# A change to a kernel

A Trainium2 kernel in raw Bass. Each change is traced through the code before it is run; then its result is given, and at the end why.

## The inputs

From the reference program:

~~~python
kernel_name = 'mk_perceiver_d1_seqx_r2_e246e9'
~~~

The reference program's inputs, by name, type and shape:

~~~text
x: float32 [8, 64, 512]
ctx_1024: float32 [8, 1601, 512]
L0_xattn_Wq: float32 [512, 512]
L0_xattn_bq: float32 [512]
L0_xattn_Wk: float32 [512, 512]
L0_xattn_bk: float32 [512]
L0_xattn_Wv: float32 [512, 512]
L0_xattn_bv: float32 [512]
L0_xattn_Wo: float32 [512, 512]
L0_xattn_bo: float32 [512]
L0_attn_Wk: float32 [512, 64]
L0_attn_Wv: float32 [512, 64]
L0_attn_Wq: float32 [8, 512, 64]
L0_attn_Wp: float32 [512, 512]
L0_attn_bp: float32 [512]
L0_ffn_rW: float32 [512, 8]
L0_ffn_rb: float32 [8]
L0_ffn_W1: float32 [8, 512, 2048]
L0_ffn_b1: float32 [8, 2048]
L0_ffn_W2: float32 [8, 2048, 512]
L0_ffn_b2: float32 [8, 512]
L0_ffn_sW1: float32 [2, 512, 2048]
L0_ffn_sb1: float32 [2, 2048]
L0_ffn_sW2: float32 [2, 2048, 512]
L0_ffn_sb2: float32 [2, 512]
~~~

## The kernel

This version passes the check below. Parts that the changes do not touch are left out, as marked.

~~~python
from contextlib import ExitStack
import concourse.bass as bass
from concourse import mybir
F32 = mybir.dt.float32
F32R = mybir.dt.float32r
BF16 = mybir.dt.bfloat16
U32 = mybir.dt.uint32
I32 = mybir.dt.int32
ALU = mybir.AluOpType
ACT = mybir.ActivationFunctionType
AX = mybir.AxisListType
P = 128
D = 512
NB = 8
# ... lines 15 to 24 left out
NPART = NPT * NB
PER = 13
NCH = PER * NB
# ... lines 28 to 37 left out
def first(i):
    return PER * (i // NPT) + 2 * (i % NPT)
# ... lines 40 to 48 left out
def key_groups(slot):
    early, late = [], []
    for i in range(1, NPART):
        f = first(i - 1)
        if chunks_of(i - 1) == 2:
            early += [(i, 0)] * (slot == f) + [(i, 2)] * (slot == f + 1)
            late += [(i, 1)] * (slot == f) + [(i, 3)] * (slot == f + 1)
        else:
            early += [(i, 0)] * (slot == f) + [(i, 2)] * (slot == f + 1) + [(i, 3)] * (slot == f + 2)
            late += [(i, 1)] * (slot == f)
    return early, late
def ending(slot, lag):
    b, r = divmod(slot - (PER - 1) - lag, PER)
    return b if r == 0 and 0 <= b < NB else None
def finished(slot):
    out, den, nrm = [], [], []
    for b in range(NB):
        lag = slot - PER * b - (PER - 1)
        last = b == NB - 1
        if lag == 1:
            out += [(b, 0)] + [(b, 1)] * last
        if lag == 2 and not last:
            out.append((b, 1))
        if lag == (2 if last else 3):
            den.append(b)
            nrm += [(b, g) for g in range(4 if last else 2)]
        if lag == 4 and not last:
            nrm += [(b, 2), (b, 3)]
    return out, den, nrm
def slot_of(t, d):
    if t == 3:
        return NCH + 2 + LAST_TILE[d]
    if t == 2 and d >= 12:
        return NCH + d - 12
    return 2 * PER * t + 2 * PER + 5 + d
def tile(slot, d):
# ... lines 85 to 90 stand in the diff
        early, late = key_groups(n)
        for d, what in STEPS:
            if tile(n, d) is not None:
                uses.append(what[:1] + (tile(n, d),) + what[1:])
# ... lines 95 to 102 stand in the diff
    ctxs = [ctx0, ctx1, ctx2, ctx3, ctx4, ctx5]
    st = ExitStack()
    with st:
        def sb(name, shape, dt=F32):
            return st.enter_context(nc.sbuf_tensor(name, shape, dt))
        bank = [st.enter_context(nc.psum_tensor(f"bank{i}", [P, 512], F32)) for i in range(4)]
        po = st.enter_context(nc.psum_tensor("po", [P, 2048], F32))
        bank += [po[:, 512 * i:512 * i + 512] for i in range(4)]
        ident = sb("ident", [P, P])
        mask = sb("mask", [P, 64])
        iota8 = sb("iota8", [P, 8])
        epsb = sb("epsb", [P, 1])
        xres = sb("xres", [P, 4, D])
# ... lines 116 to 118 left out
        mv = sb("mv", [P, 4, 2])
        sd = sb("sd", [P, 4])
        rstd = sb("rstd", [P, 4])
# ... lines 122 to 137 left out
        xa = sb("xa", [P, D])
        xaT = sb("xaT", [P, 4, P])
# ... lines 140 to 143 left out
        rs = sb("rs", [P, 8])
        Q2 = oT = xa
        pT = xaT[:, :, :].rearrange("p c k -> p (c k)")
        smv = sm[:].rearrange("p (a s) -> p a s", s=64)
# ... lines 148 to 174 left out
        iotai = xa[:, 0:264].bitcast(I32)
# ... lines 176 to 209 left out
        wsh.append(sb("wsh1", [P, 2048], F32R))
        wsl.append(sb("wsl1", [P, 2048], F32R))
# ... lines 212 to 218 left out
        wsh.append(sb("wsh2", [P, 2048], F32R))
        wsl.append(sb("wsl2", [P, 2048], F32R))
# ... lines 221 to 223 left out
        xh, xl = (xAh, xBh), (xAl, xBl)
# ... lines 225 to 232 left out
        second = (sm, xa, bot, bpt)
        xrows = nc.dram_tensor("xrows", (4 * P, D), F32, kind="Internal").ap()
        table = nc.dram_tensor("table", (NBLK * P, 3), F32, kind="Internal").ap()
        yrows = nc.dram_tensor("yrows", (2 * 4 * P + NBLK * P, D), F32, kind="Internal").ap()
        names = (
            "wk_in wv_in wq_in wo_in aq_in ap_in x_in bk_in small_in ctx_in rows_in zero_in table_in tab_in even_in odd_in even_out odd_out yz_in y_in out_in "
            "k_pe v_pe s_pe p_pe d_pe wo_pe xt_pe q_pe xa_pe q2_pe kv_pe s2_pe pt_pe o_pe pr_pe t3_pe gate_pe pos_pe wt_pe tg_pe "
            "b2_pe hu_pe dn_pe ru_pe rd_pe sc_pe end_pe "
            "wkh_act wvh_act ch_act kh_act t_act vh_act ln_act ex_act qh_act out_act rstd_act xt_act q_act "
            "exp_act xh_act gap_act wT_act ge_act wh_act rg_act yh_act "
# ... lines 243 to 249 stand in the diff
        b1_in = [st.enter_context(nc.semaphore(f"b1_{k}_in")) for k in range(NBLK)]
        pj = [bank[0], bank[1]]
        uses = projections()
        use = {u: n for n, u in enumerate(uses)}
        scb = (bank[2], bank[3])
        three = ((0, 0), (0, 1), (1, 0))
        def unit_shared(s_, kind):
            return 2 * (s_ // 2) + kind
        def unit_routed(k, q, kind):
            return 32 + 8 * k + 4 * kind + q
        def unit_split(m):
            return m if m < 32 else unit_routed(*divmod(m - 32, 4), 1)
        def slot(n):
# ... lines 263 to 271 left out
            return pj[use["v", n] % 2][0:kn, :].rearrange("p (x e d) -> p e x d", x=8, e=2)
        def s_part(n, kn, l):
            return sa[0:kn, n % 2, :].rearrange("p (e x l q) -> p e x l q", e=2, x=8, l=2)[:, :, :, l, :]
        def t_read(n, kn):
            return tt[0:kn, n % 2, :].rearrange("p (x e q) -> p e x q", x=8, e=2)
        def gathered_rows(h, l, lo):
            j, e_ = divmod(h, 2)
            r0 = 64 * j + 32 * (1 - e_ if lo else e_)
            a = po[r0:r0 + 32, 1024 * e_:1024 * e_ + 1024].rearrange("p (g c) -> p g c", g=4)
            return a[:, :, 128 * j + 64 * l:128 * j + 64 * l + 64]
# ... lines 282 to 287 stand in the diff
                e.dma_start(ctxt[:, 0:4 * n], ctxs[i % NPT][i // NPT]).then_inc(s["ctx_in"], 16)
            e.dma_start(wkt, wk).then_inc(s["wk_in"], 16)
            load_ctx(0)
            e.dma_start(bkt[:], bk).then_inc(s["bk_in"], 16)
            e.dma_start(xres[:], x).then_inc(s["x_in"], 16)
            e.dma_start(wvt[:], wv).then_inc(s["wv_in"], 16)
            e.dma_start(wqt[:], wq).then_inc(s["wq_in"], 16)
            for dst, src in ((bqt[:], bq), (bvt[:], bv), (bot[:], bo), (bpt[:], abp), (rbt[:], rb), (rwt[:], rw),
# ... lines 296 to 302 stand in the diff
                        blank[:, :, :].rearrange("p k c -> p (k c)")).then_inc(s["zero_in"], 16)
            e.wait_ge(s["cl_dve"], 1)
            load_ctx(1)
            e.wait_ge(s["cl_pool"], 1)
            load_ctx(2)
            e.wait_ge(s["q_pe"], 4)
            e.dma_start(wot[:], wo).then_inc(s["wo_in"], 16)
            for n in range(NCH):
                for i in range(3, NPART):
                    if first(i - 2) - 2 == n:
                        e.wait_ge(s["cl_pool"], i - 1)
                        load_ctx(i)
                if n == 3:
                    e.wait_ge(s["k2_pool"], 1)
                    e.dma_start(yrows[0:8 * P, :].rearrange("(p a) (b c) -> p (a b) c", p=P, b=2),
                                K2[:, :, :].rearrange("p a k -> p (a k)").unsqueeze(1).to_broadcast([P, 16, 256])
                                ).then_inc(s["yz_in"], 16)
                t = tile(n, 0)
                if t is not None:
# ... lines 322 to 324 left out
                if t is not None:
# ... lines 326 to 328 left out
                if t is not None:
                    e.wait_ge(s["pr_pe"], t + 1)
                    e.dma_start(wot[:], wo).then_inc(s["wo_in"], 16)
                if tile(n, 12) is not None:
                    store_rows(tile(n, 12))
            def load_shared(n):
                e_, r = divmod(n % 16, 8)
                q, kind = divmod(r, 2)
                e.dma_start(ring[slot(n)][:], (w1, w2)[kind][8 + e_, q]).then_inc(ring_in[slot(n)], 16)
# ... lines 338 to 356 left out
            e.wait_ge(s["da_pool"], NCH)
# ... lines 358 to 373 left out
            def load_block(k):
                ex = e.value_load(kint[0:1, k:k + 1], min_val=0, max_val=7)
                e.dma_start(b1r[:, k, :], b1[ex]).then_inc(b1_in[k], 16)
                for kind in (0, 1):
                    for q in range(4):
                        n = unit_routed(k, q, kind)
                        wait_slot(n)
                        e.dma_start(ring[slot(n)][:], (w1, w2)[kind][ex, q]).then_inc(ring_in[slot(n)], 16)
# ... lines 382 to 394 left out
            for t in range(4):
                e.wait_ge(s["sum_dve"], t + 1)
                e.dma_start(out[t], xres[:, t, :]).then_inc(s["out_in"], 16)
            e.wait_ge(s["out_in"], 64)
        def pool(e):
            e.memset(ident[:], 0.0).then_inc(s["const_pool"], 1)
            e.wait_ge(s["const_pool"], 1)
            e.affine_select(out=ident[:], in_=ident[:], compare_op=ALU.not_equal, fill=1.0, base=0,
                            pattern=[[-1, P]], channel_multiplier=1).then_inc(s["const_pool"], 1)
            e.wait_ge(s["const_pool"], 2)
            e.memset(mask[:], 0.0).then_inc(s["mask_pool"], 1)
            e.wait_ge(s["mask_pool"], 1)
            e.affine_select(out=mask[0:64, :], in_=mask[0:64, :], compare_op=ALU.is_ge, fill=-1e30, base=0,
                            pattern=[[-1, 64]], channel_multiplier=1).then_inc(s["mask_pool"], 1)
            e.wait_ge(s["mask_pool"], 2)
            e.affine_select(out=mask[64:128, :], in_=mask[64:128, :], compare_op=ALU.is_ge, fill=-1e30, base=0,
                            pattern=[[-1, 64]], channel_multiplier=1).then_inc(s["mask_pool"], 1)
            e.wait_ge(s["mask_pool"], 3)
            e.memset(ones[:], 1.0).then_inc(s["iota_pool"], 1)
            e.wait_ge(s["iota_pool"], 1)
            e.memset(tri[:], 1.0).then_inc(s["iota_pool"], 1)
            e.wait_ge(s["iota_pool"], 2)
            e.affine_select(out=tri[:], in_=tri[:], compare_op=ALU.is_ge, fill=0.0, base=-1, pattern=[[1, P]],
                            channel_multiplier=-1).then_inc(s["iota_pool"], 1)
            e.wait_ge(s["iota_pool"], 3)
            e.iota(iotai[:, 0:P], pattern=[[1, P]], base=0, channel_multiplier=0).then_inc(s["iota_pool"], 1)
            e.wait_ge(s["iota_pool"], 4)
            e.iota(iotai[:, P:P + 120], pattern=[[1, 15], [0, 8]], base=0,
                   channel_multiplier=0).then_inc(s["iota_pool"], 1)
            e.wait_ge(s["iota_pool"], 5)
            e.iota(toki[:], pattern=[[P, 4]], base=0, channel_multiplier=1).then_inc(s["iota_pool"], 1)
            e.wait_ge(s["iota_pool"], 6)
            e.iota(iotai[:, 248:248 + NBLK], pattern=[[1, NBLK]], base=2 * 4 * P,
                   channel_multiplier=NBLK).then_inc(s["iota_pool"], 1)
            e.wait_ge(s["iota_pool"], 7)
            e.memset(qbh[:].bitcast(F32), 0.0).then_inc(s["qz_pool"], 1)
            e.wait_ge(s["qz_pool"], 1)
            e.memset(qbl[:].bitcast(F32), 0.0).then_inc(s["qz_pool"], 1)
            e.wait_ge(s["qz_pool"], 2)
            e.memset(sel[:], 0.0).then_inc(s["sel_pool"], 1)
            for h in range(4):
                e.wait_ge(s["sel_pool"], h + 1)
                e.memset(sel[:, h, 32 * h:32 * h + 32], 1.0).then_inc(s["sel_pool"], 1)
            def context_lo(i):
                src, hi, lo = ctx_views(i)
                e.wait_ge(s["ch_act"], i + 1)
                e.tensor_tensor(lo, src, hi.bitcast(F32), ALU.subtract).then_inc(s["cl_pool"], 1)
            def sums(n):
                kn, w, y = chunk(n)[2], n % 2, (n // PER) % 2
                e.wait_ge(s["sl_dve"], 2 * n + 2)
                if n:
                    e.wait_ge(s["da_pool"], n)
                if n % PER == 0:
                    if n >= 2 * PER:
                        e.wait_ge(s["d_pe"], n // PER - 1)
                    else:
                        e.wait_ge(s["q_pe"], 4)
                    e.tensor_copy(dacc[0:kn, y, :], tt[0:kn, w, :]).then_inc(s["da_pool"], 1)
                else:
# ... lines 454 to 471 stand in the diff
            e.wait_ge(s["rt_dve"], RT_PAY)
            e.wait_ge(s["zero_in"], 16)
            for n_ in range(2):
                for t in range(4):
                    e.indirect_dma_start(table, bass.IndirectOffsetOnAxis(ap=gsi[:, n_, t:t + 1], axis=0),
                                         pay[:, n_, t, :], None).then_inc(s["table_in"], 16)
            e.wait_ge(s["table_in"], 128)
            e.dma_start(tab[:], table.rearrange("(k p) c -> p k c", p=P)).then_inc(s["tab_in"], 16)
            blocks = e.value_load(kint[0:1, 15:16], min_val=0, max_val=NBLK)
            def fetch(k):
                if k == 0:
                    e.wait_ge(s["rt_dve"], RT_TAB)
                    e.wait_ge(s["rows_in"], 64)
# ... lines 485 to 507 left out
        def pe(e):
# ... lines 509 to 516 left out
            def keys(i, g):
# ... lines 518 to 520 left out
                if g == 0:
                    e.wait_ge(s["ch_act"], i + 1)
                    if i:
                        e.wait_ge(s["cl_pool"], i)
# ... lines 525 to 532 left out
            def values(n):
                i, k, kn = chunk(n)
                u = i % 2
                dst = take("v", n)
                if n == 0:
                    e.wait_ge(s["wvl_dve"], 1)
                for c in range(4):
                    for x_, (a, b) in enumerate(three):
                        m = e.matmul(dst[0:kn, :], (cxh, cxl)[a][:, u, c, k * P:k * P + kn], (wvh, wvl)[b][:, c, :],
                                     start=(c == 0 and x_ == 0), stop=(c == 3 and x_ == 2))
                m.then_inc(s["v_pe"], 1)
# ... lines 544 to 575 left out
            def denominators(b):
                dst = take("d", b)
                e.wait_ge(s["da_pool"], PER * b + PER)
                if b == 0:
                    e.wait_ge(s["sel_pool"], 5)
# ... lines 581 to 590 left out
                m.then_inc(s["wo_pe"], 1)
            def turn(t, dst):
                e.wait_ge(s["xn_dve"], t + 1)
                for c in range(4):
                    m = e.transpose(dst[:, c * P:(c + 1) * P], xn[:, t, c * P:(c + 1) * P], ident[:])
                m.then_inc(s["xt_pe"], 1)
            def gate(t):
                dst = take("g", t)
                e.wait_ge(s["proj_read"], use["t3", t] + 1)
                for c in range(4):
                    m = e.matmul(dst[:, 0:8], xaT[:, c, :], rwt[:, c, :], start=(c == 0), stop=(c == 3))
# ... lines 602 to 614 stand in the diff
            def self_queries(t):
                dst = take("q", t)
                e.wait_ge(s["proj_read"], use["turn", t] + 1)
                e.wait_ge(s["aq_in"], 16 * (t + 1))
                for h in range(4):
                    for c in range(4):
                        m = e.matmul(dst[:, P * h:P * h + P], wqt[:, c, P * h:P * h + P], xaT[:, c, :],
                                     start=(c == 0), stop=(c == 3))
                m.then_inc(s["q2_pe"], 1)
            def self_keys(t):
                dst = take("kv", t)
                if t == 0:
                    e.wait_ge(s["small_in"], 176)
                for c in range(4):
                    e.matmul(dst[:, 0:P], akt[:, c, :], xaT[:, c, :], start=(c == 0), stop=(c == 3))
                for c in range(4):
                    m = e.matmul(dst[:, P:2 * P], xaT[:, c, :], avt[:, c, :], start=(c == 0), stop=(c == 3))
                m.then_inc(s["kv_pe"], 1)
            def self_scores(t):
                dst = take("sc", t)[:].rearrange("p (r m b s) -> p r m b s", r=2, m=2, b=2)
                e.wait_ge(s["proj_read"], use["kv", t] + 1)
                for b in range(2):
                    for mp in range(2):
                        c0 = 256 * b + 128 * mp
                        m = e.matmul(dst[:, :, mp, b, :], Q2[:, c0:c0 + 128], K2[:, :, 64 * b:64 * b + 64],
                                     start=True, stop=True)
# ... lines 641 to 647 stand in the diff
            def attended(t, b):
                dst = take("o", t, b)
                r = slice(64 * b, 64 * b + 64)
                e.wait_ge(s["proj_read"], use["pt", t] + 1)
                e.matmul(dst[:], V2[r, :], pT[r, :], start=True, stop=True).then_inc(s["o_pe"], 1)
            def self_output(t):
                dst = take("pr", t)
                e.wait_ge(s["proj_read"], use["o", t, 1] + 1)
                e.wait_ge(s["ap_in"], 16 * (t + 1))
                for hp in range(4):
# ... lines 658 to 663 left out
            for n in range(2):
                values(n)
# ... lines 666 to 672 left out
                for c in range(4):
                    m = e.matmul(dst[:], wqt[:, c, g * P:(g + 1) * P], xT[:, c, :], start=(c == 0), stop=(c == 3))
                m.then_inc(s["q_pe"], 1)
            def shared_up(s_):
                p, r = divmod(s_, NSH)
                un = unit_shared(s_, 0)
                if s_ % 2 == 0:
                    e.wait_ge(s["wl_dve"], un + 1)
                if s_ >= 2:
                    e.wait_ge(s["ge_act"], s_ - 1)
# ... lines 683 to 689 stand in the diff
                    for c in range(4):
                        for w_, x_ in ((wsh, xh), (wsh, xl), (wsl, xh)):
                            m = e.matmul(dst, w_[un % 3][:, 512 * c + col:512 * c + col + 128], x_[p][:, c, :],
                                         start=(k_ == 0), stop=(k_ == 11))
                            k_ += 1
                m.then_inc(s["hu_pe"], 1)
            def shared_down(s_):
                p, r = divmod(s_, NSH)
                un = unit_shared(s_, 1)
                if s_ % 2 == 0:
                    e.wait_ge(s["wl_dve"], un + 1)
                e.wait_ge(s["hd_dve"], 2 * s_ + 2)
                if s_ == 0:
                    e.wait_ge(s["out_dve"], 8 * NB)
# ... lines 704 to 711 left out
            def positions():
                e.wait_ge(s["rt_dve"], RT_SEL8)
                e.wait_ge(s["proj_read"], len(uses))
# ... lines 715 to 743 left out
            for n in range(NSLOT):
                early, late = key_groups(n)
                if tile(n, 0) is not None:
                    output(tile(n, 0))
                if tile(n, 2) is not None:
                    turn_rows(tile(n, 2))
                if tile(n, 3) is not None:
                    self_queries(tile(n, 3))
                if tile(n, 4) is not None:
                    self_keys(tile(n, 4))
                if tile(n, 5) is not None:
                    self_scores(tile(n, 5))
                if tile(n, 8) is not None:
                    turn_attention(tile(n, 8))
                if tile(n, 9) is not None:
                    attended(tile(n, 9), 0)
                if tile(n, 10) is not None:
                    attended(tile(n, 10), 1)
                if tile(n, 11) is not None:
                    self_output(tile(n, 11))
                if tile(n, 13) is not None:
                    turn_third(tile(n, 13))
                if tile(n, 14) is not None:
                    gate(tile(n, 14))
                if n < NCH:
                    scores(n)
                for i, g in early:
                    keys(i, g)
                for b in finished(n)[1]:
                    denominators(b)
                if 1 <= n < NCH + 1 and (n - 1) % PER:
# ... lines 775 to 782 stand in the diff
                    shared_up(n - NCH)
                if n == ROUTE + 1:
                    positions()
                if n == ROUTE + 3:
                    turn_weights()
                if n == ROUTE + 11:
                    turn_fetched(0)
                if n > NCH:
                    shared_down(n - NCH - 1)
                if n == ROUTE + 5:
# ... lines 793 to 801 left out
            def routed(k):
                y = k % 2
                for q in range(4):
# ... lines 805 to 813 left out
                    e.wait_ge(ring_in[slot(un)], ring_value(un))
                    if q == 0:
                        e.wait_ge(s["xg_dve"], k + 1)
                    for jj in range(4):
                        for c in range(4):
                            m = e.matmul(bank[q % 2][:, P * jj:P * jj + P],
                                         ring[slot(un)][:, 512 * c + P * jj:512 * c + P * jj + P], xg[:, y, c, :],
# ... lines 821 to 849 left out
        def act(e):
            def context_hi(i):
# ... lines 852 to 855 left out
                if i >= 2:
                    e.wait_ge(s["k_pe"], 4 * (i - 2) + 4)
                    e.wait_ge(s["v_pe"], first(i - 2) + chunks_of(i - 2))
                e.copy(hi, src).then_inc(s["ch_act"], 1)
            def keys_hi(i, g):
# ... lines 861 to 864 left out
                if i >= 2 and g == 0:
                    e.wait_ge(s["s_pe"], 2 * (first(i - 2) + chunks_of(i - 2)))
# ... lines 867 to 874 left out
            def queries_hi(b, h):
                r = slice(32 * h, 32 * h + 32)
                if b == 0 and h == 0:
                    e.wait_ge(s["q_act"], 4)
                    e.wait_ge(s["qz_pool"], 2)
# ... lines 880 to 882 left out
            def root(l, t):
                e.wait_ge(s["bn_dve"], 2 * norm(l, t) + 2)
                e.activation(sd[:, t:t + 1], mv[:, t, 1:2], ACT.Ln, bias=epsb[:, 0:1]).then_inc(s["rstd_act"], 1)
                e.wait_ge(s["rstd_act"], 2 * norm(l, t) + 1)
                e.activation(rstd[:, t:t + 1], sd[:, t:t + 1], ACT.Exp, scale=-0.5).then_inc(s["rstd_act"], 1)
# ... lines 888 to 891 left out
            def split_hi(t):
                e.wait_ge(s["proj_read"], use["t3", t] + 1)
                if t == 2:
                    e.wait_ge(s["d_pe"], NB)
                e.copy(xh[t // 2][:, :, P * (t % 2):P * (t % 2) + P], xaT[:]).then_inc(s["xh_act"], 1)
            def weights_hi(m):
                un = unit_split(m)
                e.wait_ge(ring_in[slot(un)], ring_value(un))
# ... lines 900 to 902 left out
                e.copy(wsh[m % 3][:], ring[slot(un)][:]).then_inc(s["wh_act"], 1)
# ... lines 904 to 919 left out
            for c in (slice(0, 2), slice(2, 4)):
# ... lines 921 to 944 left out
            for n in range(NSLOT):
# ... lines 946 to 948 left out
                if n < NCH:
                    w, kn = n % 2, chunk(n)[2]
                    if n >= 2:
                        e.wait_ge(s["da_pool"], n - 1)
# ... lines 953 to 956 left out
                    for hb in range(2):
                        r = slice(512 * hb, 512 * hb + 512)
# ... lines 959 to 962 left out
                if n < NCH:
                    for hb in range(2):
                        r = slice(512 * hb, 512 * hb + 512)
# ... lines 966 to 969 left out
                if ending(n, 1) is not None:
                    batch_low(ending(n, 1))
                for i in range(2, NPART):
                    if first(i - 1) - 2 == n:
                        context_hi(i)
                b, h = divmod(n + 5, PER)
                if 0 < b < NB and h < 4:
                    queries_hi(b, h)
                if tile(n, 0) is not None:
                    root(1, tile(n, 0))
                for half in range(2):
                    t = tile(n, 5 + half)
                    if t is not None:
                        e.wait_ge(s["sm_dve"], 2 * t + 2)
                        for a in range(4 * half, 4 * half + 4):
                            m = e.activation(smv[:, a, :], smv[:, a, :], ACT.Exp, bias=mx[:, a:a + 1],
                                             accum_out=rs[:, a:a + 1])
                        m.then_inc(s["exp_act"], 1)
                if tile(n, 11) is not None:
                    root(2, tile(n, 11))
                if tile(n, 14) is not None:
# ... lines 991 to 1050 left out
        def vector(e):
            def keys_lo(i, g):
                u, n = i % 2, width(i)
                e.wait_ge(s["kh_act"], 4 * i + g + 1)
                e.scalar_tensor_tensor(kl[:, u, g, 0:n], pj[use["k", i, g] % 2][:, 0:n], bkt[:, g:g + 1],
                                       kh[:, u, g, 0:n].bitcast(F32), ALU.add,
                                       ALU.subtract).then_inc(s["proj_read"], 1)
            def values_lo(n):
                kn = chunk(n)[2]
                e.wait_ge(s["vh_act"], n + 1)
                e.tensor_tensor(v_lo(n, kn), v_read(n, kn), v_hi(n, kn).bitcast(F32), ALU.subtract).then_inc(s["proj_read"], 1)
            def queries_lo(b, h):
                r = slice(32 * h, 32 * h + 32)
                e.wait_ge(s["qh_act"], 4 * b + h + 1)
                e.tensor_tensor(qbl[r, b % 2, :, 64 * h:64 * h + 64], qc[r, :, 64 * b:64 * b + 64],
                                qbh[r, b % 2, :, 64 * h:64 * h + 64].bitcast(F32),
                                ALU.subtract).then_inc(s["ql_dve"], 1)
            def weights(n, hb):
                kn, w, r = chunk(n)[2], n % 2, slice(512 * hb, 512 * hb + 512)
# ... lines 1070 to 1072 left out
            def weights_hi(n, hb):
                kn, x_ = chunk(n)[2], slice(4 * hb, 4 * hb + 4)
                e.wait_ge(s["f_dve"], 2 * n + hb + 1)
                if n >= 2:
                    e.wait_ge(s["p_pe"], n - 1)
                e.tensor_copy(s_part(n, kn, 0)[:, :, x_, :], t_read(n, kn)[:, :, x_, :]).then_inc(s["sh_dve"], 1)
            def weights_lo(n, hb):
                kn, x_ = chunk(n)[2], slice(4 * hb, 4 * hb + 4)
                e.wait_ge(s["sh_dve"], 2 * n + hb + 1)
                e.tensor_tensor(s_part(n, kn, 1)[:, :, x_, :], t_read(n, kn)[:, :, x_, :],
                                s_part(n, kn, 0)[:, :, x_, :].bitcast(F32), ALU.subtract).then_inc(s["sl_dve"], 1)
            def stats_of(l, t):
                e.bn_stats(stats[:, t, :], xres[:, t, :]).then_inc(s["bn_dve"], 1)
                e.wait_ge(s["bn_dve"], 2 * norm(l, t) + 1)
# ... lines 1087 to 1093 stand in the diff
            def turned(t, src):
                e.wait_ge(s["xt_pe"], t + 1)
                e.tensor_copy(xT[:, :, t * P:(t + 1) * P],
# ... lines 1097 to 1102 stand in the diff
                e.tensor_copy(Q2[:].rearrange("p (b h t) -> p b h t", b=2, h=4),
                              pj[use["q", t] % 2][:].rearrange("p (h b t) -> p b h t", b=2, h=4)).then_inc(s["proj_read"], 1)
            def self_keys(t):
                src = pj[use["kv", t] % 2]
                e.wait_ge(s["kv_pe"], t + 1)
                if t == 0:
                    e.wait_ge(s["k2_pool"], 1)
                    e.wait_ge(s["yz_in"], 16)
                for j in range(2):
                    e.tensor_copy(K2[64 * j:64 * j + 64, j, :], src[64 * j:64 * j + 64, 0:P])
                e.tensor_copy(V2[:], src[:, P:2 * P]).then_inc(s["proj_read"], 1)
            def masked(t):
                if t == 0:
                    e.wait_ge(s["mask_pool"], 3)
                e.wait_ge(s["s2_pe"], t + 1)
                e.scalar_tensor_tensor(smv, pj[use["sc", t] % 2][:].rearrange("p (a s) -> p a s", s=64), ASCALE,
                                       mask[:].unsqueeze(1).to_broadcast([P, 8, 64]), ALU.mult,
                                       ALU.add).then_inc(s["proj_read"], 1)
                e.wait_ge(s["proj_read"], use["sc", t] + 1)
                e.tensor_reduce(mx[:], smv, AX.X, ALU.max).then_inc(s["sm_dve"], 1)
                e.wait_ge(s["sm_dve"], 2 * t + 1)
                e.tensor_scalar(mx[:], mx[:], -1.0, None, ALU.mult).then_inc(s["sm_dve"], 1)
# ... lines 1125 to 1132 stand in the diff
            def attended(t, b):
                ov = oT[:].rearrange("p (h b t) -> p h b t", h=4, b=2)
                e.wait_ge(s["o_pe"], 2 * t + b + 1)
                src = pj[use["o", t, b] % 2][:].rearrange("p (h x t) -> p h x t", h=4, x=2)
                for x_ in range(2):
                    q = slice(64 * x_, 64 * x_ + 64)
                    m = e.tensor_copy(ov[q, :, b, :], src[q, :, x_, :])
                m.then_inc(s["proj_read"], 1)
            def self_output(t):
                e.wait_ge(s["pr_pe"], t + 1)
                e.wait_ge(s["bp_pool"], t + 1)
                e.tensor_tensor(xres[:, t, :], pj[use["pr", t] % 2][:], xres[:, t, :],
# ... lines 1145 to 1148 left out
            def split_lo(t):
                c = slice(P * (t % 2), P * (t % 2) + P)
                e.wait_ge(s["xh_act"], t + 1)
                e.tensor_tensor(xl[t // 2][:, :, c], xaT[:], xh[t // 2][:, :, c].bitcast(F32),
                                ALU.subtract).then_inc(s["xl_dve"], 1)
# ... lines 1154 to 1156 left out
            def weights_split(m):
                e.wait_ge(s["wh_act"], m + 1)
                e.tensor_tensor(wsl[m % 3][:], ring[slot(unit_split(m))][:], wsh[m % 3][:].bitcast(F32),
                                ALU.subtract).then_inc(s["wl_dve"], 1)
            def hidden(s_):
# ... lines 1162 to 1166 left out
                e.tensor_scalar(hh[:, s_ % 4, :], hr[:, s_ % 2, :], 0.5, None, ALU.mult).then_inc(s["hd_dve"], 1)
                e.wait_ge(s["hd_dve"], 2 * s_ + 1)
                e.scalar_tensor_tensor(hl[:, s_ % 4, :], hr[:, s_ % 2, :], 0.5, hh[:, s_ % 4, :].bitcast(F32), ALU.mult,
                                       ALU.subtract).then_inc(s["hd_dve"], 1)
            def batch_out(b, part):
                y = b % 2
                if b >= 2:
                    e.wait_ge(s["cr_dve"], 12 * (b - 2) + 12)
                for h in range(4):
                    r = slice(32 * h, 32 * h + 32)
                    if part == 0:
                        e.wait_ge(s["out_act"], 4 * b + h + 1)
                        e.tensor_tensor(cU[r, y, :, :], gathered_rows(h, 0, False), lows[r, :, :],
                                        ALU.add).then_inc(s["out_dve"], 1)
                    else:
                        e.wait_ge(s["out_dve"], 8 * b + h + 1)
                        e.tensor_tensor(cU[r, y, :, :], gathered_rows(h, 1, False), cU[r, y, :, :],
                                        ALU.add).then_inc(s["out_dve"], 1)
# ... lines 1185 to 1189 left out
            def normalised(b, g):
# ... lines 1191 to 1198 left out
                e.tensor_tensor(cU[:, y, g, :], cU[:, y, g, :], rd, ALU.mult).then_inc(s["cr_dve"], 1)
# ... lines 1200 to 1202 left out
            def output(t):
                e.wait_ge(s["wo_pe"], t + 1)
                e.tensor_tensor(xres[:, t, :], pj[use["w", t] % 2][:], xres[:, t, :],
# ... lines 1206 to 1210 left out
            e.wait_ge(s["iota_pool"], 7)
# ... lines 1212 to 1216 left out
            e.wait_ge(s["const_pool"], 2)
            e.tensor_copy(identb[:], ident[:]).then_inc(s["idb_dve"], 1)
            for c in range(2):
                e.wait_ge(s["wkh_act"], c + 1)
                e.tensor_tensor(wkl[:, 2 * c:2 * c + 2, :], wkt[:, 2 * c:2 * c + 2, :],
                                wkh[:, 2 * c:2 * c + 2, :].bitcast(F32), ALU.subtract).then_inc(s["wkl_dve"], 1)
            src, hi, lo = ctx_views(0)
            e.wait_ge(s["ch_act"], 1)
            e.tensor_tensor(lo, src, hi.bitcast(F32), ALU.subtract).then_inc(s["cl_dve"], 1)
            e.wait_ge(s["x_in"], 16)
            for t in range(4):
                stats_of(0, t)
                if t:
                    rows(0, t - 1)
            rows(0, 3)
# ... lines 1232 to 1234 left out
            e.tensor_tensor(wvl[:], wvt[:], wvh[:].bitcast(F32), ALU.subtract).then_inc(s["wvl_dve"], 1)
# ... lines 1236 to 1242 left out
            e.tensor_scalar(bqs[:], bqt[:], XSCALE, None, ALU.mult).then_inc(s["bqs_dve"], 1)
            for t in range(4):
                e.tensor_tensor(xres[:, t, :], xres[:, t, :], bot[:], ALU.add).then_inc(s["xr_dve"], 1)
# ... lines 1246 to 1252 left out
            def experts_chosen():
# ... lines 1254 to 1258 left out
                step(e.tensor_tensor(pr[:, :, 0], top[:, :, 1], top[:, :, 0], ALU.subtract))
                step(e.tensor_copy(tif[:], tidx[:]))
                for n_ in range(2):
                    step(e.tensor_tensor(oh[:, n_, :, :], iota8[:].unsqueeze(1).to_broadcast([P, 4, 8]),
                                         tif[:, :, n_:n_ + 1].to_broadcast([P, 4, 8]), ALU.is_equal))
                step(e.tensor_tensor(sel8[:], oh[:, 0, :, :], oh[:, 1, :, :], ALU.add))
            def expert_weights():
# ... lines 1266 to 1268 left out
                step(e.tensor_tensor(pr[:, :, 3], pr[:, :, 2], pr[:, :, 1], ALU.mult))
                for n_ in range(2):
                    step(e.tensor_tensor(ohw[:, n_, :, :], oh[:, n_, :, :],
                                         pr[:, :, 2 + n_:3 + n_].to_broadcast([P, 4, 8]), ALU.mult))
                step(e.memset(wts[:], 0.5))
                step(e.tensor_tensor(wts[:, :, 0:8], ohw[:, 0, :, :], ohw[:, 1, :, :], ALU.add))
            def block_starts():
# ... lines 1276 to 1287 left out
                step(e.tensor_tensor(kcmp[:], kio[:], end.unsqueeze(1).to_broadcast([P, 15, 8]), ALU.is_ge))
# ... lines 1289 to 1292 left out
                step(e.tensor_tensor(base[:], end, nbk[:, 1, :], ALU.subtract))
                step(e.scalar_tensor_tensor(gsl[:], base[:].unsqueeze(1).to_broadcast([P, 4, 8]), 128.0,
                                            bank[0][:, 0:32].rearrange("p (t e) -> p t e", t=4), ALU.mult, ALU.add))
                step(e.tensor_tensor(gse[:], oh[:], gsl[:].unsqueeze(1).to_broadcast([P, 2, 4, 8]), ALU.mult))
                step(e.tensor_reduce(gs[:], gse[:], AX.X, ALU.add))
            def placed():
                step(e.tensor_copy(gsi[:], gs[:]))
                step(e.tensor_copy(pay[:, :, :, 0], toki[:].unsqueeze(1).to_broadcast([P, 2, 4])))
# ... lines 1301 to 1303 left out
            def listed():
                e.wait_ge(s["tab_in"], 16)
                step(e.tensor_copy(tabi[:], tab[:, :, 0:3:2].rearrange("p k c -> p c k")))
                e.wait_ge(s["wide_pool"], 1)
# ... lines 1308 to 1310 left out
            def added(t, src):
                e.tensor_tensor(xres[:, t, :], xres[:, t, :], src, ALU.add).then_inc(s["add_dve"], 1)
# ... lines 1313 to 1321 left out
                e.tensor_copy(xg[:, y, :, :],
                              bank[3 if k else 1][:].rearrange("p (c k) -> p c k", c=4)).then_inc(s["xg_dve"], 1)
            for n in range(NSLOT):
                early, late = key_groups(n)
                if 1 <= n < NCH - 1:
                    values_lo(n + 1)
                t = tile(n, 0)
                if t is not None:
                    if t == 0:
                        e.wait_ge(s["xr_dve"], 4)
# ... lines 1332 to 1339 stand in the diff
                    self_queries(tile(n, 3))
                if tile(n, 4) is not None:
                    self_keys(tile(n, 4))
                if tile(n, 5) is not None:
                    masked(tile(n, 5))
                if tile(n, 7) is not None:
                    softmax(tile(n, 7))
                if tile(n, 8) is not None:
                    attention_turned(tile(n, 8))
                if tile(n, 9) is not None:
                    attended(tile(n, 9), 0)
                if tile(n, 10) is not None:
                    attended(tile(n, 10), 1)
                t = tile(n, 11)
                if t is not None:
# ... lines 1355 to 1368 stand in the diff
                    denominators(b)
                if n < NCH:
                    weights(n, 0)
                    weights(n, 1)
                    weights_hi(n, 0)
                    weights_lo(n, 0)
# ... lines 1375 to 1381 stand in the diff
                    weights_hi(n, 1)
                    weights_lo(n, 1)
                b, h = divmod(n + 5, PER)
                if 0 < b < NB and h < 4:
                    queries_lo(b, h)
                if n == NCH - 1:
                    weights_split(0)
                if NCH <= n < NCH + 2 * NSH:
                    if n == NCH:
                        weights_split(1)
# ... lines 1392 to 1407 left out
            def routed(k):
                for q in range(4):
# ... lines 1410 to 1418 left out
                    e.tensor_tensor(hTl[:, 4 * q:4 * q + 4, :], hv, hTh[:, 4 * q:4 * q + 4, :].bitcast(F32),
                                    ALU.subtract).then_inc(s["rh_dve"], 1)
# ... lines 1421 to 1432 left out
                if k >= NDIR:
                    e.wait_ge(s["yh_act"], k + 1)
                    e.scalar_tensor_tensor(yl, bank[2][:], tab[:, k, 1:2], yh.bitcast(F32), ALU.mult,
                                           ALU.subtract).then_inc(s["yl_dve"], 1)
# ... lines 1437 to 1447 left out
            for t in range(4):
                e.tensor_tensor(xres[:, t, :], bank[4 + t][:], xres[:, t, :], ALU.add).then_inc(s["sum_dve"], 1)
# ... lines 1450 to 1455 left out
def kernel(**inputs):
# ... lines 1457 to 1461 left out
    def rows(w):
        return c(w.reshape(4, P, -1).transpose(1, 0, 2))
    def spread(v):
        return c(np.broadcast_to(v.reshape(1, -1), (P, v.size)))
    ctxT = a["ctx_1024"].transpose(0, 2, 1).reshape(NB, 4, P, SKV).transpose(0, 2, 1, 3)
    arrays = {"x": c(a["x"].reshape(4, P, D).transpose(1, 0, 2))}
    for i, (k0, n) in enumerate(PARTS):
        arrays[f"ctx{i}"] = c(ctxT[:, :, :, k0:k0 + n]).reshape(NB, P, 4 * n)
    arrays["wq"] = rows(a["L0_xattn_Wq"].T)
    arrays["bq"] = c(a["L0_xattn_bq"].reshape(4, P).T)
    arrays["wk"] = rows(a["L0_xattn_Wk"].T)
    arrays["bk"] = c(a["L0_xattn_bk"].reshape(4, P).T)
    arrays["wv"] = rows(a["L0_xattn_Wv"].T)
    arrays["bv"] = c(np.broadcast_to(a["L0_xattn_bv"].reshape(4, P).T[:, :, None], (P, 4, 64)))
    arrays["wo"] = rows(a["L0_xattn_Wo"].T)
    arrays["bo"] = spread(a["L0_xattn_bo"])
    arrays["ak"] = rows(np.concatenate([a["L0_attn_Wk"]] * 2, axis=1))
    arrays["av"] = rows(np.concatenate([a["L0_attn_Wv"]] * 2, axis=1))
    arrays["aq"] = rows(a["L0_attn_Wq"].transpose(1, 0, 2).reshape(D, D))
    arrays["ap_"] = rows(a["L0_attn_Wp"].reshape(4, 2, 64, D).transpose(1, 0, 2, 3).reshape(D, D))
    arrays["abp"] = spread(a["L0_attn_bp"])
    arrays["rw"] = rows(a["L0_ffn_rW"])
# ... lines 1484 to 1497 left out
    return r.results[0]["out_0"].reshape(NB, NQ, D)
~~~

## The check

Each version is built for the chip and then run in the instruction-level simulator with its race detector on. The run must end, and the outputs must be finite and agree with the reference within bounds. A version can fail by a data race, a semaphore race, a deadlock, NaN or inf, wrong values, a read of memory that it has not written, or a refusal by the build. The simulator fills memory that was never written with NaN and refuses most reads of bytes that still belong to an earlier tile.

## Change 1, to the kernel above

~~~diff
--- before.py
+++ after.py
@@ -85,6 +85,10 @@
     return next((t for t in range(4) if slot_of(t, d) == slot), None)
 def norm(l, t):
     return t if l == 0 else 4 + 2 * t + l - 1
+def values_in(slot):
+    if slot < NCH - 4:
+        return slot + 2
+    return {NCH - 3: NCH - 2, NCH - 2: NCH - 1}.get(slot)
 def projections():
     uses = [("k", 0, g) for g in range(4)] + [("v", 0), ("v", 1)]
     for n in range(NSLOT):
@@ -95,8 +99,8 @@
         uses += [("k", i, g) for i, g in early]
         uses += [("d", b) for b in finished(n)[1]]
         uses += [("k", i, g) for i, g in late]
-        if n + 2 < NCH:
-            uses.append(("v", n + 2))
+        if values_in(n) is not None:
+            uses.append(("v", values_in(n)))
     return uses
 def build(nc, x, ctx0, ctx1, ctx2, ctx3, ctx4, ctx5, wq, bq, wk, bk, wv, bv, wo, bo, ak, av, aq, ap_, abp, rw, rb,
           w1, b1, w2, b2, out):
@@ -243,7 +247,7 @@
             "pad_dve eps_dve iota_dve idb_dve wkl_dve wvl_dve cl_dve bqs_dve xr_dve proj_read f_dve sh_dve sl_dve "
             "ql_dve out_dve cr_dve bn_dve xn_dve xa_dve xt_dve sm_dve nrm_dve xl_dve rt_dve hd_dve "
             "zero_dve wide_dve wl_dve xg_dve gt_dve rh_dve yl_dve add_dve last_dve sum_dve "
-            "const_pool mask_pool iota_pool qz_pool sel_pool cl_pool da_pool k2_pool bp_pool wide_pool"
+            "const_pool mask_pool iota_pool qz_pool sel_pool cl_pool da_pool k2_pool bp_pool wide_pool xa_pool nm_pool xl_pool"
         ).split()
         s = {n: st.enter_context(nc.semaphore(n)) for n in names}
         ring_in = [st.enter_context(nc.semaphore(f"ring{i}_in")) for i in range(NR)]
@@ -282,6 +286,11 @@
         def ctx_views(i):
             n, u = width(i), i % 2
             return (ctxt[:, 0:4 * n].rearrange("p (c k) -> p c k", c=4), cxh[:, u, :, 0:n], cxl[:, u, :, 0:n])
+        def wait_rows(e, l, t):
+            if t < 3:
+                e.wait_ge(s["xa_pool"], 2 * t + l)
+            else:
+                e.wait_ge(s["xa_dve"], l)
         def sync(e):
             def load_ctx(i):
                 n = width(i)
@@ -296,7 +305,7 @@
                              (b1s[:, 0, :], b1[8]), (b1s[:, 1, :], b1[9]), (b2t[:], b2), (akt[:], ak), (avt[:], av)):
                 e.dma_start(dst, src).then_inc(s["small_in"], 16)
             def store_rows(t):
-                e.wait_ge(s["xa_dve"], 2 * t + 2)
+                wait_rows(e, 2, t)
                 e.dma_start(xrows[P * t:P * t + P, :], xa[:]).then_inc(s["rows_in"], 16)
             e.wait_ge(s["zero_dve"], 2)
             e.dma_start(table.rearrange("(p k) c -> p (k c)", p=P),
@@ -454,18 +463,40 @@
                     e.tensor_tensor(dacc[0:kn, y, :], dacc[0:kn, y, :], tt[0:kn, w, :],
                                     ALU.add).then_inc(s["da_pool"], 1)
             def biased(t):
-                e.wait_ge(s["xa_dve"], 2 * t + 1)
+                wait_rows(e, 1, t)
                 e.tensor_tensor(xres[:, t, :], xres[:, t, :], bpt[:], ALU.add).then_inc(s["bp_pool"], 1)
+            def rows(l, t):
+                e.wait_ge(s["rstd_act"], 2 * norm(l, t) + 2)
+                if l == 1 and t:
+                    e.wait_ge(s["rows_in"], 16 * t)
+                e.tensor_scalar(xa[:], xres[:, t, :], mv[:, t, 0:1], rstd[:, t:t + 1], ALU.subtract,
+                                ALU.mult).then_inc(s["xa_pool"], 1)
+            def attention_scaled(t):
+                e.wait_ge(s["nrm_dve"], t + 1)
+                e.tensor_tensor(smv, smv, rs[:].unsqueeze(2).to_broadcast([P, 8, 64]), ALU.mult).then_inc(s["nm_pool"], 1)
+            def split_lo(t):
+                c = slice(P * (t % 2), P * (t % 2) + P)
+                e.wait_ge(s["xh_act"], t + 1)
+                e.tensor_tensor(xl[t // 2][:, :, c], xaT[:], xh[t // 2][:, :, c].bitcast(F32),
+                                ALU.subtract).then_inc(s["xl_pool"], 1)
             e.memset(K2[:], 0.0).then_inc(s["k2_pool"], 1)
             context_lo(1)
-            for n in range(NCH):
+            for n in range(NCH + 3):
+                if 1 <= n < NCH + 1:
+                    sums(n - 1)
+                if tile(n, 1) is not None and tile(n, 1) < 3:
+                    rows(1, tile(n, 1))
+                if tile(n, 3) is not None and tile(n, 3) < 3:
+                    biased(tile(n, 3))
+                if tile(n, 7) is not None and tile(n, 7) < 3:
+                    attention_scaled(tile(n, 7))
+                if tile(n, 12) is not None and tile(n, 12) < 3:
+                    rows(2, tile(n, 12))
+                if tile(n, 14) is not None and tile(n, 14) < 3:
+                    split_lo(tile(n, 14))
                 for i in range(2, NPART):
-                    if first(i - 1) - 2 == n:
+                    if first(i - 1) - 2 == n - 1:
                         context_lo(i)
-                sums(n)
-                t = tile(n, 3)
-                if t is not None and t < 3:
-                    biased(t)
             biased(3)
             e.wait_ge(s["wo_pe"], 4)
             e.iota(iotaw, pattern=[[1, D]], base=0, channel_multiplier=0).then_inc(s["wide_pool"], 1)
@@ -602,13 +633,13 @@
                 m.then_inc(s["gate_pe"], 1)
             def turn_third(t):
                 dst = take("t3", t)
-                e.wait_ge(s["xa_dve"], 2 * t + 2)
+                wait_rows(e, 2, t)
                 for c in range(4):
                     m = e.transpose(dst[:, c * P:(c + 1) * P], xa[:, c * P:(c + 1) * P], ident[:])
                 m.then_inc(s["t3_pe"], 1)
             def turn_rows(t):
                 dst = take("turn", t)
-                e.wait_ge(s["xa_dve"], 2 * t + 1)
+                wait_rows(e, 1, t)
                 for c in range(4):
                     m = e.transpose(dst[:, c * P:(c + 1) * P], xa[:, c * P:(c + 1) * P], ident[:])
                 m.then_inc(s["xa_pe"], 1)
@@ -641,7 +672,10 @@
                 m.then_inc(s["s2_pe"], 1)
             def turn_attention(t):
                 dst = take("pt", t)
-                e.wait_ge(s["nrm_dve"], 2 * t + 2)
+                if t < 3:
+                    e.wait_ge(s["nm_pool"], t + 1)
+                else:
+                    e.wait_ge(s["nrm_dve"], 5)
                 for hp in range(4):
                     m = e.transpose(dst[:, P * hp:P * hp + P], sm[:, P * hp:P * hp + P], ident[:])
                 m.then_inc(s["pt_pe"], 1)
@@ -683,7 +717,9 @@
                 else:
                     e.wait_ge(s["f_dve"], 2 * NCH)
                 if r == 0:
-                    e.wait_ge(s["xl_dve"], 2 * p + 2)
+                    e.wait_ge(s["xl_pool"], 2 + p)
+                    if p == 1:
+                        e.wait_ge(s["xl_dve"], 1)
                 for i in range(2):
                     dst, k_ = bank[2 + s_ % 2][:, 256 * i:256 * i + 256], 0
                     col = 256 * (s_ % 2) + 128 * i
@@ -775,8 +811,8 @@
                     weighted(n - 1)
                 for i, g in late:
                     keys(i, g)
-                if n + 2 < NCH:
-                    values(n + 2)
+                if values_in(n) is not None:
+                    values(values_in(n))
                 if 1 <= n < NCH + 1 and (n - 1) % PER == 0:
                     weighted(n - 1)
                 if NCH <= n < NCH + 2 * NSH:
@@ -1087,7 +1123,7 @@
                 e.bn_aggr(mv[:, t, :], stats[:, t, :]).then_inc(s["bn_dve"], 1)
             def rows(l, t):
                 e.wait_ge(s["rstd_act"], 2 * norm(l, t) + 2)
-                if l == 1 and t:
+                if l == 1:
                     e.wait_ge(s["rows_in"], 16 * t)
                 e.tensor_scalar(xa[:] if l else xn[:, t, :], xres[:, t, :], mv[:, t, 0:1], rstd[:, t:t + 1],
                                 ALU.subtract, ALU.mult).then_inc(s["xa_dve" if l else "xn_dve"], 1)
@@ -1097,6 +1133,7 @@
                               src[:].rearrange("p (c k) -> p c k", c=4)).then_inc(s["xt_dve"], 1)
             def rows_turned(t):
                 e.wait_ge(s["xa_pe"], t + 1)
+                e.wait_ge(s["xl_pool"], t)
                 e.tensor_copy(pT, pj[use["turn", t] % 2][:]).then_inc(s["proj_read"], 1)
             def self_queries(t):
                 e.wait_ge(s["q2_pe"], t + 1)
@@ -1125,8 +1162,10 @@
             def softmax(t):
                 e.wait_ge(s["exp_act"], 2 * t + 2)
                 e.reciprocal(rs[:], rs[:]).then_inc(s["nrm_dve"], 1)
-                e.wait_ge(s["nrm_dve"], 2 * t + 1)
-                e.tensor_tensor(smv, smv, rs[:].unsqueeze(2).to_broadcast([P, 8, 64]), ALU.mult).then_inc(s["nrm_dve"], 1)
+                if t == 3:
+                    e.wait_ge(s["nrm_dve"], t + 1)
+                    e.tensor_tensor(smv, smv, rs[:].unsqueeze(2).to_broadcast([P, 8, 64]),
+                                    ALU.mult).then_inc(s["nrm_dve"], 1)
             def attention_turned(t):
                 e.wait_ge(s["pt_pe"], t + 1)
                 e.tensor_copy(pT, pj[use["pt", t] % 2][:]).then_inc(s["proj_read"], 1)
@@ -1332,8 +1371,8 @@
                     output(t)
                     e.wait_ge(s["proj_read"], use["w", t] + 1)
                     stats_of(1, t)
-                if tile(n, 1) is not None:
-                    rows(1, tile(n, 1))
+                if tile(n, 1) == 3:
+                    rows(1, 3)
                 if tile(n, 2) is not None:
                     rows_turned(tile(n, 2))
                 if tile(n, 3) is not None:
@@ -1355,14 +1394,18 @@
                     self_output(t)
                     e.wait_ge(s["proj_read"], use["pr", t] + 1)
                     stats_of(2, t)
-                if tile(n, 12) is not None:
-                    rows(2, tile(n, 12))
+                if tile(n, 12) == 3:
+                    rows(2, 3)
                 if tile(n, 13) is not None:
                     third_turned(tile(n, 13))
                 t = tile(n, 14)
                 if t is not None:
                     gated(t)
-                    split_lo(t)
+                    if t == 3:
+                        split_lo(t)
+                for b, part in finished(n)[0]:
+                    if part and b < NB - 1:
+                        batch_out(b, part)
                 for i, g in early:
                     keys_lo(i, g)
                 for b in finished(n)[1]:
@@ -1375,7 +1418,8 @@
                 for i, g in late:
                     keys_lo(i, g)
                 for b, part in finished(n)[0]:
-                    batch_out(b, part)
+                    if part == 0 or b == NB - 1:
+                        batch_out(b, part)
                 for b, g in finished(n)[2]:
                     normalised(b, g)
                 if n < NCH:
~~~

### Trace

1. The diff in order.
 - `values_in` and `projections`: the use order of the `pj` banks near the end.
 - Names: `xa_pool`, `nm_pool`, `xl_pool`.
 - `wait_rows`; `store_rows` waits through it.
 - Pool: new `rows`, `attention_scaled`, `split_lo` (xa, smv, xl); `sums` and `context_lo` shifted by one trip; 107 trips.
 - PE: waits of `turn_third`, `turn_rows`, `turn_attention`, `shared_up`; `values(values_in(n))`.
 - Vector: `rows` of l = 1 and 2, the multiply of `softmax`, and `split_lo` keep tile 3 only; `rows_turned` waits on `xl_pool`; `batch_out` part 1 moves up.

2. Constants. PER=13, NB=8, NCH=104. Six ctx tensors fit NPT=6, NPART=48, the sixth part having three chunks (10, 11, 12). `slot_of(t,d)`: tile 0 is 31+d, tile 1 57+d, tile 2 83+d for d<12 and 104, 105, 106 for d=12..14, tile 3 from 106. `range(NCH + 3)` reaches 106, so tile 2's d=14 is run. `sums(n - 1)` for 1≤n<105 gives 0..103, all of them.

3. Does moving values break the order of `proj_read`? values_in(99)=101, (100)=None, (101)=102, (102)=103, (103)=None; every chunk appears once. For i=47, first(46)=99: groups 0, 1 fall in slot 99 and 2, 3 in slot 100. Uses run v100 | k0 k1 v101 | k2 k3 | v102 | v103. Vector runs v100 k0 k1 (99), v101 k2 k3 (100), `values_lo(102)` (101), `values_lo(103)` (102). The sequences agree, so the parity and counts hold.

4. Can slot 101 now lock, since Vector begins it by reading v102, which PE issues late in its own slot 101? Ahead of it PE has `scores(101)` and `weighted(100)`; 100 % 13 = 9 puts the latter before `values`. Their visible inputs are key part 47, finished by Vector in slot 100, and the split weights of chunk 100 (`sl_dve` 202), also slot 100. The `pj` bank was last read as k2 or k3 in slot 100. Nothing printed sends PE to Vector's slot 101 work. The bodies of scores and weighted are left out.

5. Semaphore values of xa. Pool `rows(1,t)` brings `xa_pool` to 2t+1 and `rows(2,t)` to 2t+2; `wait_rows` asks 2t+l. Tile 0: 1, 2; tile 2: 5, 6. For tile 3 Vector gives `xa_dve` 1 then 2, and the wait is l. These match, including `biased(3)` after the loop.

6. Is xa safe now that two engines write it? `rows(1,0)` on Pool overwrites `iotai`, read early by Vector. Pool first waits `rstd_act` 10, which follows `bn_dve` 10, issued on Vector far behind those reads; the Trainium skill states Vector's queue is strict FIFO. Within a tile: Pool rows, PE `turn_rows`, `xa_pe`, Vector `rows_turned`, then Q2 over xa. PE's `self_output` reads oT and gives `pr_pe`; Vector self_output, stats, ACT root, then Pool `rows(2,t)`. For the next tile, `rows_in` 16t covers the store, while `third_turned(t-1)` on Vector before `stats_of(1,t)` covers PE's read. Tile 3: Vector waits `rows_in` 48, after `xa_pool` 6. Ordered.

7. mv, rstd and xres: does `stats_of(2,t)` overwrite mv under Pool's read? Vector's `self_output` waits `bp_pool` t+1, and `biased(t)` itself waits on `xa_pool` 2t+1. That wait also separates Pool's read and write of `xres`. `root(2,t)` follows the same stats. Closed.

8. Softmax. One reciprocal per tile gives `nrm_dve` t+1; Pool waits t+1, multiplies smv in SBUF, gives `nm_pool` t+1, and PE waits that. Tile 3: reciprocal makes 4, Vector waits 4, its multiply makes 5, PE waits 5. Could `masked(t+1)` or ACT's `accum_out=rs` overtake Pool? Vector's `attention_turned(t)` waits `pt_pe` t+1, behind `nm_pool` t+1; masked comes later, and ACT waits `sm_dve`. Ordered.

9. `split_lo`. Pool reads xaT after `xh_act` t+1, itself after `proj_read` of t3. The next writer of xaT is `rows_turned(t+1)`, with `xl_pool` t+1 waited. `shared_up` needs tiles 0, 1 for p=0 (`xl_pool` 2), and tiles 2, 3 for p=1 (`xl_pool` 3, `xl_dve` 1). The counts fit. Storage behind xBl is left out; `split_hi(2)` waits `d_pe` 8, which stands behind `da_pool` 104 and hence every `sl_dve`, so readers of the attention weights before it are covered.

10. Does Pool's shifted loop starve anyone? ACT slot n waits `da_pool` n-1, i.e. sums(n-2), the first act of Pool trip n-1. Trip 38: sums(37), then `attention_scaled(0)` awaits Vector slot 38; ACT 39 needs only `da_pool` 38. Trip 45: sums(44), then split_lo(0) awaits ACT slot 45, which needs `da_pool` 44. `context_lo(i)` is now in trip first(i-1)-1, and PE's keys(i,0) need it in slot first(i-1). First case: context_lo(2) in trip 1 after sums(0), keys(2,0) in slot 2. `load_ctx(3)` at sync slot 0 waits `cl_pool` 2; slot 0's work needs only parts 0 to 2. No cycle.

11. End: denominators(7) in slot 105 needs `da_pool` 104, from trip 104. Trip 104 also runs `rows(2,2)`, whose statistics come from slot 94; trip 106 runs split_lo(2) after `d_pe` 8. `rows_turned(3)` needs `xl_pool` 3, which depends on ACT's split_hi(2) and t3 of slot 105, both before `rows_turned(3)`. LAST_TILE is left out.

12. `batch_out` part 1 moves earlier in slot 13b+14. It waits `out_dve` 8b+h+1 from part 0 in slot 13b+13 and follows `out_act` already waited. Batch 7 keeps both parts in order in slot 104. Earlier release of `po` cannot hurt the later writer.

13. Operand legality. Pool's new operands are all SBUF, and `split_lo` has the same form as `context_lo`, with F32 inputs and an F32R result; the row op is a tensor_scalar with two fp32 pointer scalars. No PSUM operand reaches Pool. There is no new storage.

14. Weighing. No printed line yields a lasting fault. The riskiest new access is Pool writing xa between Vector and PE users; `rstd_act`, `rows_in` and `xa_pool` close it. The residue is a left-out wait still naming `xa_dve` or `xl_dve` with an old count, or an alias of xBl. The forecast is a pass.

Verdict before the run: it passes the check (chance of passing: 80 in 100).

### Result

The version passed the check. It also gave the right result on a Trainium2 chip.

## Why change 1 passed

A near version deadlocked:

~~~text
DeadlockException: Deadlock detected!
simulate(): machine quiescent with 15 timeline(s) still parked — deadlock:
  Core 0: DVE waits for an instruction of its own.
  The program has branches, so an instruction said to be still to come may never run.
  Core 0: DVE is stuck at I-13226 (TensorTensor, kernel.py:1222): out_dve (Sem183) is 56 and must be >= 57. DVE I-13226 (TensorTensor, kernel.py:12
~~~

From that version to this one:

~~~diff
--- before.py
+++ after.py
@@ -1405,5 +1405,5 @@
                         split_lo(t)
                 for b, part in finished(n)[0]:
-                    if part:
+                    if part and b < NB - 1:
                         batch_out(b, part)
                 for i, g in early:
@@ -1419,5 +1419,5 @@
                     keys_lo(i, g)
                 for b, part in finished(n)[0]:
-                    if part == 0:
+                    if part == 0 or b == NB - 1:
                         batch_out(b, part)
                 for b, g in finished(n)[2]:
~~~

The easiest place to break is the split of `batch_out` into two loops. For b below 7, `finished` returns (b, 0) at lag 1, slot 13b+13, and (b, 1) at lag 2, slot 13b+14. Moving part 1 above `keys_lo` therefore leaves it a slot behind its part 0. The last batch differs: `out += [(b, 0)] + [(b, 1)] * last` returns both parts at lag 1, slot 104.

Part 1 waits `e.wait_ge(s["out_dve"], 8 * b + h + 1)`, and only part 0 on the same Vector queue supplies that value. Batches 0 to 6 leave `out_dve` at 56; batch 7, head 0, needs 57.

The near version's bare `if part:` put (7, 1) ahead of (7, 0) in slot 104. Its message fits: "DVE waits for an instruction of its own", `out_dve` "is 56 and must be >= 57". The skill pages describe Vector as strict FIFO, so the later part 0 could not pass the wait.

Here `if part and b < NB - 1:` keeps (7, 1) out of the early loop, and `if part == 0 or b == NB - 1:` runs both parts in list order. The deciding rule comes from the code's counts and the queue order, and the message confirms it. This version also gave the right result on a chip; no chip run of the near version is shown.

The trace in hindsight. Step 12 decided it: part 1 of batch b runs in slot 13b+14, waits `out_dve` 8b+h+1, and "Batch 7 keeps both parts in order in slot 104". It did not work out the value 57 against 56. The counts recheck: `rstd_act` 10 for `rows(1,0)`, `nrm_dve` 5 for tile 3, `xl_pool` 3 with `xl_dve` 1 for p=1, and the chunk order 100 to 103 of step 3.

Steps 2, 6, 9 and 11 lean on left-out lines: `LAST_TILE`, the body of `third_turned`, and storage behind xBl. Step 4 leans on the bodies of `scores` and `weighted`. The pass turned up no stale wait on `xa_dve` or `xl_dve` and no harmful alias in the version run.

To carry over. When a step of a software pipeline is moved earlier in its slot on one in-order queue, check the last item separately: if its producer and consumer share a slot there, a wait on that queue's own semaphore can come before the increment.
